# A change to a kernel

A Trainium2 kernel in Tile. Each change is traced through the code before it is run; then its result is given, and at the end why.

## The inputs

The reference program's inputs, by name, type and shape:

~~~text
L0_attn_x: float32 [16, 256, 128]
L0_attn_W_qkv: float32 [128, 384]
L0_attn_ln_gamma: float32 [8]
L0_attn_ln_beta: float32 [8]
L0_attn_W_proj: float32 [128, 128]
L0_attn_b_proj: float32 [128]
L0_ffn_Wqkv: float32 [6, 128, 3072]
L0_ffn_q_scale: float32 [6, 64]
L0_ffn_k_scale: float32 [6, 64]
L0_ffn_Wo: float32 [6, 1024, 128]
L0_ffn_ln_g: float32 [6, 128]
L0_ffn_ln_b: float32 [6, 128]
L0_ffn_W1: float32 [6, 128, 682]
L0_ffn_b1: float32 [6, 682]
L0_ffn_W2: float32 [6, 341, 128]
L0_ffn_b2: float32 [6, 128]
~~~

## The kernel

This version passes the check below.

~~~python
from contextlib import ExitStack
import numpy as np
import concourse.bass as bass
import concourse.tile as tile
from concourse import mybir
from concourse.masks import make_identity
from concourse._compat import with_exitstack
F32 = mybir.dt.float32
FR = mybir.dt.float32r
HP = mybir.dt.float16
BF = mybir.dt.bfloat16
AF = mybir.ActivationFunctionType
ALU = mybir.AluOpType
AX = mybir.AxisListType
PSUM = bass.MemoryType.PSUM
DEPTH = 6
LAYERS = 6
WB = 2
NV = 3
NSUM = 6
LAG_S, LAG_P, LAG_V, LAG_W = 1, 2, 3, 5
AT_P = tuple(c / 6 for c in range(6))
AT_E, AT_V, AT_W, AT_S = (0.2, 0.3), (0.1, 0.45), (0.47,), (0.72,)
AT_F = ((0.86,), (0.06, 0.74, 0.88), (0.03, 0.27, 0.8), (0.1, 0.35))
AT_L = 0.71
SECOND_GATE = 4
LOAD_AT = 6
LOAD_T = 10
SPLIT = (2, 3, 2, 1)
SPLIT0 = (2, 2, 2, 1, 1)
USE = dict(p=0, t=1, w=1, s=2, f=3)
USE_V = (1, 2)
LQ0, LH0, LS0, LO0, LN0 = 2, 4, 6, 7, 9
F0 = (0.3, 0.3, 0.6, 0.4, 0.6, 0.3)
NB = 16
NG = 4
GB = 4
H = 16
EPS = 1e-5
CHUNKS = ((0, 128), (128, 128), (256, 85))
SDIV = 16.0
QPRE = 2.0 / SDIV
KPRE = 4.0
MASK = 1e30
VPRE = 16.0
WOPRE = 64.0
WPRE = 64.0
W1PRE = 32.0
@with_exitstack
def kernel_body(
    ctx: ExitStack,
    tc: tile.TileContext,
    x_in,
    w0,
    g0,
    be0,
    wp0,
    bp0,
    wqkv,
    qsc,
    ksc,
    wo,
    lng,
    lnb,
    w1,
    b1,
    w2,
    b2,
    tabs,
    masks,
    out,
):
    nc = tc.nc
    V, S, G, T = nc.vector, nc.scalar, nc.gpsimd, nc.tensor
    dma = nc.sync.dma_start
    const = ctx.enter_context(tc.tile_pool(name="const", bufs=1))
    dpool = ctx.enter_context(tc.tile_pool(name="dram", bufs=1, space=bass.MemoryType.DRAM))
    ident = const.tile([128, 128], F32, name="ident")
    make_identity(nc, ident)
    onesm = const.tile([128, 128], F32, name="onesm")
    G.memset(onesm, 1.0 / 128.0)
    center = const.tile([128, 128], F32, name="center")
    V.tensor_tensor(center, ident, onesm, ALU.subtract)
    epst = const.tile([128, 1], F32, name="epst")
    G.memset(epst, EPS)
    tiny = const.tile([128, 1], F32, name="tiny")
    G.memset(tiny, 1e-36)
    xg = [const.tile([128, GB, 257], F32, name=f"xg{g}") for g in range(NG)]
    for g in range(NG):
        G.memset(xg[g][64:128, :, 0:1], 0.0)
    r1d = [dpool.tile([128, 8, 128], F32, name=f"r1d{g}") for g in range(NG)]
    wpool = ctx.enter_context(tc.tile_pool(name="wpool", bufs=1))
    w2s = [wpool.tile([128, 3, 128], F32, name=f"w2t{n}") for n in range(2)]
    b1s = [wpool.tile([128, 2, 3], F32, name=f"b1t{n}") for n in range(2)]
    for n in range(2):
        G.memset(w2s[n], 0.0)
        G.memset(b1s[n], 0.0)
    w1s = [wpool.tile([128, 2, 2, 384], HP, name=f"w1hl{n}") for n in range(2)]
    wos = [wpool.tile([128, 2, 8, 128], HP, name=f"wohl{n}") for n in range(2)]
    b2s = [wpool.tile([128, 1], F32, name=f"b2t{n}") for n in range(2)]
    wqs = [[wpool.tile([128, 2, 512], HP, name=f"wqkv{k}_{n}") for n in range(6)] for k in range(2)]
    tqs = {}
    class Tl:
        pass
    last_pe = []
    def here(made):
        if last_pe:
            tc.add_manual_dep(
                made.ins,
                last_pe[0].name,
                mybir.DependencyInfo(mybir.DependencyClass.NoSync, mybir.DependencyReason.DATA),
                reason="plan",
            )
    def fetch(*args):
        here(dma(*args))
    def wraw():
        return wpool.tile([128, 512], F32, name="wraw", bufs=2)
    def halves(dst, raw, by):
        here(S.activation(dst[:, 0], raw, AF.Copy, scale=by))
        here(V.scalar_tensor_tensor(dst[:, 1], raw, by, dst[:, 0], ALU.mult, ALU.subtract))
    def column(dst, src):
        fetch(dst, src.rearrange("(f o) -> f o", o=1))
    class Piece:
        def __init__(self, load, *steps):
            self.load, self.steps = load, steps
    def piece_qkv(i, n):
        h = Tl()
        def load():
            h.raw = wraw()
            fetch(h.raw, wqkv[i][:, n * 512 : n * 512 + 512])
        return Piece(load, lambda: halves(wqs[i % 2][n], h.raw, WPRE))
    def piece_wo(i, hb):
        h = Tl()
        m = slice(hb * 4, hb * 4 + 4)
        def load():
            h.raw = wraw().rearrange("p (m c) -> p m c", c=128)
            fetch(h.raw, wo[i][:, m])
        return Piece(load, lambda: halves(wos[i % 2][:, :, m], h.raw, WOPRE))
    def piece_tq(i):
        h = Tl()
        def load():
            h.tab = wraw().rearrange("p (s j f g d) -> p s j f g d", s=2, j=2, f=2, g=2)
            fetch(h.tab, tabs)
            h.rep = wpool.tile([128, 2, 64], F32, name="rep", bufs=1)
            for s, src in ((0, qsc), (1, ksc)):
                fetch(h.rep[:, s], src[i].partition_broadcast(128))
        def step(s):
            if s == 0:
                tqs[i] = wpool.tile([128, 2, 2, 2, 2, 32], F32, name="tq", bufs=2)
            tq = tqs[i]
            rep = h.rep[:, s].rearrange("p (f o d) -> p f o d", f=2, o=1).to_broadcast([128, 2, 2, 32])
            for pt in range(2):
                here(V.tensor_tensor(tq[:, s, pt], h.tab[:, s, pt], rep, ALU.mult))
        return Piece(load, lambda: step(0), lambda: step(1))
    def piece_w1(i, t, bank, mm):
        h = Tl()
        w1hl, b1t = w1s[i % 2], b1s[i % 2]
        def load():
            h.gb = wpool.tile([128, 2], F32, name="gb", bufs=2)
            column(h.gb[:, 0:1], lng[i])
            column(h.gb[:, 1:2], lnb[i])
            h.raw = wraw()
            G.memset(h.raw[:, 341:384], 0.0)
            fetch(h.raw[:, 0:341], w1[i][:, t * 341 : t * 341 + 341])
            for n, (a, k) in enumerate(CHUNKS):
                column(b1t[0:k, t, n : n + 1], b1[i][t * 341 + a : t * 341 + a + k])
        def shift():
            pm = bank()
            for n in range(3):
                mm(pm[:, n : n + 1], h.raw[:, n * 128 : n * 128 + 128], h.gb[:, 1:2], start=(n == 0), stop=(n == 2))
            V.tensor_tensor(b1t[:, t], b1t[:, t], pm[:, 0:3], ALU.add)
            if t == 0:
                V.tensor_scalar(b1t[:, 0], b1t[:, 0], W1PRE, None, ALU.mult)
            here(V.tensor_scalar(h.raw[:, 0:384], h.raw[:, 0:384], h.gb[:, 0:1], None, ALU.mult))
        def centre():
            pm = bank()
            mm(pm[:, 0:384], center, h.raw[:, 0:384], start=True, stop=True)
            S.copy(h.raw[:, 0:384], pm[:, 0:384])
            halves(w1hl[:, :, t], h.raw[:, 0:384], W1PRE)
        return Piece(load, shift, centre)
    def piece_w2(i):
        w2t = w2s[i % 2]
        def load():
            for n, (a, k) in enumerate(CHUNKS):
                fetch(w2t[0:k, n], w2[i][a : a + k])
            column(b2s[i % 2], b2[i])
        return Piece(load, lambda: here(V.tensor_scalar(w2t, w2t, 1.0 / W1PRE, None, ALU.mult)))
    def weights(i, bank, mm):
        pieces = [piece_qkv(i, n) for n in range(6)] + [piece_wo(i, hb) for hb in range(2)] + [piece_tq(i)]
        pieces += [piece_w1(i, t, bank, mm) for t in range(2)] + [piece_w2(i)]
        pieces[0].load()
        yield
        for k, one in enumerate(pieces):
            for n, step in enumerate(one.steps):
                if n == len(one.steps) - 1 and k + 1 < len(pieces):
                    pieces[k + 1].load()
                step()
                yield
    S.preload_act_table_set("natural_log_exp_and_others")
    def merge(parts):
        todo = []
        for off, n, gen in parts:
            for c in range(n):
                todo.append(((c + off) / n, len(todo), gen))
        for _, _, gen in sorted(todo, key=lambda e: e[:2]):
            next(gen, None)
    def merge_at(parts):
        todo = [(at, k, gen) for k, (places, gen) in enumerate(parts) for at in places]
        for _, _, gen in sorted(todo, key=lambda e: e[:2]):
            next(gen, None)
    def pin(made):
        if last_pe:
            tc.add_manual_dep(
                made.ins,
                last_pe[0].name,
                mybir.DependencyInfo(mybir.DependencyClass.NoSync, mybir.DependencyReason.DATA),
                reason="pin",
            )
        last_pe[:] = [made.ins]
    before, opened = [], []
    def behind(made, *firsts):
        for first in firsts:
            tc.add_manual_dep(
                made.ins,
                first.name,
                mybir.DependencyInfo(mybir.DependencyClass.NoSync, mybir.DependencyReason.DATA),
                reason="table",
            )
    def tab(*args, **how):
        made = S.activation(*args, **how)
        if opened:
            behind(made, opened[-1])
        before.append(made.ins)
    def gelu(*args, first=False, **how):
        made = S.activation(*args, **how)
        if first:
            behind(made, *before)
            del before[:]
        else:
            behind(made, opened[-1])
        opened[:] = [made.ins]
        return made
    def mul(*args, **how):
        pin(T.matmul(*args, **how))
    def flip(*args):
        pin(T.transpose(*args))
    def first_attention(p1, p2, p3, pqp, psp0, pop, pyp, ptp=None):
        ptp = ptp or pyp
        def rsqrt(dst, src, scale):
            if dst.shape[1] != 128:
                S.activation(dst, src, AF.Ln, bias=epst, scale=scale)
                S.activation(dst, dst, AF.Exp, scale=-0.5)
                return
            n = dst.shape[1]
            a = p3.tile([128, n], F32, name=f"rqa{n}")
            b = p3.tile([128, n], F32, name=f"rqb{n}")
            V.tensor_scalar(b, src, scale, EPS, ALU.mult, ALU.add)
            S.activation(a, b, AF.Ln)
            S.activation(a, a, AF.Exp, scale=-0.5)
            V.tensor_tensor(b, b, a, ALU.mult)
            V.tensor_tensor(b, b, a, ALU.mult)
            V.tensor_scalar(b, b, -0.5, 1.5, ALU.mult, ALU.add)
            V.tensor_tensor(dst, b, a, ALU.mult)
        def row_stats(xt, pre):
            mu = p3.tile([128, 4], F32, name=f"{pre}mu")
            rs = p3.tile([128, 4], F32, name=f"{pre}rs")
            sq = p3.tile([128, 128], F32, name="sq0")
            for t in range(4):
                S.activation(sq, xt[:, t], AF.Copy, scale=-1.0 / 128.0, accum_out=mu[:, t : t + 1])
            for t in range(4):
                S.activation(sq, xt[:, t], AF.Square, bias=mu[:, t : t + 1], accum_out=rs[:, t : t + 1])
            rsqrt(rs, rs, 1.0 / 128.0)
            return mu, rs
        U = {}
        class Unit:
            pass
        def load_x(u):
            e = U[u] = Unit()
            e.xt = p3.tile([128, 4, 128], F32, name="xt", bufs=5)
            dma(e.xt, x_in[2 * u : 2 * u + 2].rearrange("b (j t) c -> t (b j) c", j=2))
        w0r = p1.tile([128, 384], F32, name="w0r", bufs=1)
        load_x(0)
        dma(w0r, w0)
        wp = p3.tile([128, 2, 128], F32, name="wp", bufs=1)
        for c in range(2):
            dma(wp[c * 64 : c * 64 + 64], wp0)
        gam = p1.tile([128, 8], F32, name="gam", bufs=1)
        bet = p1.tile([128, 8], F32, name="bet", bufs=1)
        bpt = p3.tile([128, 128], F32, name="bpt", bufs=1)
        dma(gam, g0.partition_broadcast(128))
        dma(bet, be0.partition_broadcast(128))
        dma(bpt, bp0.partition_broadcast(128))
        pm = pqp.tile([128, 512], F32, name="pq")
        T.matmul(pm[:, 0:384], onesm, w0r, start=True, stop=True)
        V.tensor_tensor(w0r, w0r, pm[:, 0:384], ALU.subtract)
        w3 = w0r[:, 0:256].rearrange("p (h d) -> p h d", d=8)
        wm = p1.tile([128, 32], F32, name="wm", bufs=1)
        V.tensor_reduce(wm, w3, AX.X, ALU.add)
        V.tensor_scalar(wm, wm, 0.125, None, ALU.mult)
        V.tensor_tensor(w3, w3, wm.unsqueeze(2).to_broadcast([128, 32, 8]), ALU.subtract)
        w0hl = p1.tile([128, 2, 384], FR, name="w0hl", bufs=1)
        V.tensor_copy(w0hl[:, 0], w0r)
        V.tensor_tensor(w0hl[:, 1], w0r, w0hl[:, 0].bitcast(F32), ALU.subtract)
        NV0 = 12
        v0 = [p3.tile([128, 2, 8, 18], HP, name=f"v0_{t}", bufs=1) for t in range(NV0)]
        for t in range(NV0):
            G.memset(v0[t][:, 0, :, 16:18], 1.0)
            G.memset(v0[t][:, 1, :, 16:18], 0.0)
        def stage_load(u):
            if u:
                load_x(u)
            e = U[u]
            _, e.rs = row_stats(e.xt, "a")
            e.rv = p1.tile([128, 4], F32, name="rv")
            V.tensor_scalar(e.rv, e.rs, VPRE, None, ALU.mult)
            yield
            e.xnt = p1.tile([128, 2, 4, 128], FR, name="xnt")
            pt = ptp.tile([128, 4, 128], F32, name="pt" if ptp is not pyp else "py")
            for t in range(4):
                T.transpose(pt[:, t], e.xt[:, t], ident)
            S.copy(e.xnt[:, 0], pt)
            V.tensor_tensor(e.xnt[:, 1], pt, e.xnt[:, 0].bitcast(F32), ALU.subtract)
            G.tensor_tensor(e.xt, e.xt, bpt.unsqueeze(1).to_broadcast([128, 4, 128]), ALU.add)
            yield
        def stage_qkv(u):
            e = U[u]
            e.qk = p1.tile([128, 4, 256], F32, name="qk")
            for t in range(4):
                pq = pqp.tile([128, 512], F32, name="pq")
                for n, (a, b) in enumerate(((0, 0), (0, 1), (1, 0))):
                    T.matmul(pq[:, 0:384], e.xnt[:, a, t], w0hl[:, b], start=(n == 0), stop=(n == 2))
                S.activation(e.qk[:, t], pq[:, 0:256], AF.Copy, scale=e.rs[:, t : t + 1])
                v = v0[(4 * u + t) % NV0]
                pv = pq[:, 256:384].rearrange("p (m e) -> p m e", m=8)
                rv = e.rv[:, t : t + 1]
                S.activation(v[:, 0, :, 0:16], pv, AF.Copy, scale=rv)
                V.scalar_tensor_tensor(v[:, 1, :, 0:16], pv, rv, v[:, 0, :, 0:16], ALU.mult, ALU.subtract)
                yield
            qk3 = e.qk.rearrange("p t (h d) -> p (t h) d", d=8)
            sq = p1.tile([128, 128, 8], F32, name="sqk")
            S.activation(sq, qk3, AF.Square)
            sm = p1.tile([128, 128], F32, name="sm")
            V.tensor_reduce(sm, sq, AX.X, ALU.add)
            rsqrt(sm, sm, 0.125)
            V.tensor_tensor(qk3, qk3, sm.unsqueeze(2).to_broadcast([128, 128, 8]), ALU.mult)
            G.tensor_tensor(qk3, qk3, gam.unsqueeze(1).to_broadcast([128, 128, 8]), ALU.mult)
            G.tensor_tensor(qk3, qk3, bet.unsqueeze(1).to_broadcast([128, 128, 8]), ALU.add)
            yield
        def stage_heads(u):
            e = U[u]
            e.hl = []
            for s in range(2):
                src = e.qk[:, :, s * 128 : s * 128 + 128].rearrange("p t (h d) -> p t h d", d=8)
                hl = p1.tile([128, 4, 16, 4, 8], HP, name=f"hl{s}")
                for t in range(4):
                    hi, lo = hl[:, t, :, 0], hl[:, t, :, 2 if s else 1]
                    S.copy(hi, src[:, t])
                    G.tensor_tensor(lo, src[:, t], hi, ALU.subtract)
                    if s:
                        V.tensor_copy(hl[:, t, :, 1:4:2], hl[:, t, :, 0:3:2])
                    else:
                        V.tensor_copy(hl[:, t, :, 2:4], hl[:, t, :, 0:2])
                tr = p2.tile([128, 4, 4, 128], HP, name=f"tr{s}")
                nc.sync.dma_start_transpose(
                    tr.rearrange("p t i q -> p (t i) q"), hl.rearrange("p t h a d -> p (t h a d)")
                )
                e.hl.append(tr)
                yield
        def stage_soft(u, n2):
            e = U[u]
            p0 = p2.tile([128, 2, 8, 128], F32, name="p0")
            for n in range(2):
                t = 2 * n2 + n
                for jj in range(2):
                    ps = psp0.tile([128, 4, 2, 64], F32, name="ps")
                    for i in range(4):
                        for c in range(2):
                            cols = slice(64 * c, 64 * c + 64)
                            for vp in range(2):
                                r = slice(64 * jj + 32 * vp, 64 * jj + 32 * vp + 32)
                                T.matmul(
                                    ps[64 * vp : 64 * vp + 64, i, c],
                                    e.hl[0][r, t, i, cols],
                                    e.hl[1][r, t, i, cols],
                                    start=True,
                                    stop=True,
                                )
                    nm = p2.tile([128, 8], F32, name="nm0", bufs=4)
                    psf = ps.rearrange("p i c k -> p (i c) k")
                    V.tensor_reduce(nm, psf, AX.X, ALU.max)
                    V.tensor_tensor(
                        p0[:, n, 4 * jj : 4 * jj + 4].rearrange("p i (c k) -> p (i c) k", c=2),
                        psf,
                        nm.unsqueeze(2).to_broadcast([128, 8, 64]),
                        ALU.subtract,
                    )
                    yield
            e.pt = {}
            for n in range(2):
                pf = p0[:, n]
                S.activation(pf, pf, AF.Exp)
                ph = p2.tile([128, 2, 8, 128], HP, name="ph")
                S.copy(ph[:, 0], pf)
                G.tensor_tensor(ph[:, 1], pf, ph[:, 0], ALU.subtract)
                e.pt[n] = p3.tile([128, 16, 128], HP, name="pt0", bufs=3)
                nc.sync.dma_start_transpose(e.pt[n], ph.rearrange("p l m k -> p (l m k)"))
                yield
        def stage_out(u, n2):
            e = U[u]
            for n in range(2):
                t = 2 * n2 + n
                pt0 = e.pt[n]
                v = v0[(4 * u + t) % NV0]
                o0 = p3.tile([128, 2, 8, 8], F32, name="o0")
                for c in range(2):
                    r = slice(64 * c, 64 * c + 64)
                    po = pop.tile([128, 8, 18], F32, name="po")
                    for gm in range(8):
                        p = gm % 4 * 2 + gm // 4
                        for q, (a, b) in enumerate(((0, 0), (0, 1), (1, 0))):
                            T.matmul(po[:, p], pt0[r, a * 8 + gm], v[r, b, p], start=(q == 0), stop=(q == 2))
                    rc = p3.tile([128, 8], F32, name="rc0")
                    V.reciprocal(rc, po[:, :, 16])
                    for hp in range(2):
                        h = slice(64 * hp, 64 * hp + 64)
                        V.tensor_tensor(
                            o0[h, c],
                            po[h, :, hp * 8 : hp * 8 + 8],
                            rc[h].unsqueeze(2).to_broadcast([64, 8, 8]),
                            ALU.mult,
                        )
                yield
                py = pyp.tile([128, 512], F32, name="py")
                T.transpose(py[:, 0:128], o0.rearrange("p c a b -> p (c a b)"), ident)
                ot0 = p3.tile([128, 128], F32, name="ot0")
                S.copy(ot0, py[:, 0:128])
                py = pyp.tile([128, 512], F32, name="py")
                for c in range(2):
                    r = slice(64 * c, 64 * c + 64)
                    for hp in range(2):
                        T.matmul(
                            py[r, 0:128],
                            ot0[r, hp * 64 : hp * 64 + 64],
                            wp[r, hp],
                            start=(hp == 0),
                            stop=(hp == 1),
                        )
                V.scalar_tensor_tensor(e.xt[:, t], py[:, 0:128], 1.0 / VPRE, e.xt[:, t], ALU.mult, ALU.add)
                yield
        def stage_norm(u):
            e = U[u]
            g, hb = divmod(u, 2)
            dma(r1d[g][:, 4 * hb : 4 * hb + 4], e.xt)
            mu, rs = row_stats(e.xt, "b")
            xn = p3.tile([128, 4, 128], F32, name="xn")
            V.tensor_tensor(mu, mu, rs, ALU.mult)
            for t in range(4):
                S.activation(xn[:, t], e.xt[:, t], AF.Identity, bias=mu[:, t : t + 1], scale=rs[:, t : t + 1])
            yield
            pt = ptp.tile([128, 4, 128], F32, name="pt" if ptp is not pyp else "py")
            for t in range(4):
                T.transpose(pt[:, t], xn[:, t], ident)
            pb = pt.rearrange("p (b j) t -> p b (j t)", j=2)
            S.copy(xg[g][0:64, 2 * hb : 2 * hb + 2, 0:256], pb[0:64])
            S.copy(xg[g][64:128, 2 * hb : 2 * hb + 2, 1:257], pb[64:128])
            yield
        NU = 8
        first_weights = weights(0, lambda: pqp.tile([128, 512], F32, name="pq"), T.matmul)
        for k in range(2 * NU + LN0):
            parts = []
            for lag, step, off, n, stage in (
                (0, 2, F0[0], 2, stage_load),
                (LH0, 2, F0[1], 2, stage_heads),
                (LQ0, 2, F0[2], 5, stage_qkv),
                (LS0, 1, F0[3], 6, stage_soft),
                (LO0, 1, F0[4], 4, stage_out),
                (LN0, 2, F0[5], 2, stage_norm),
            ):
                m, n2 = divmod(k - lag, 2)
                if 0 <= m < NU and (step == 1 or n2 == 0):
                    parts.append((off, n, stage(m, n2) if step == 1 else stage(m)))
            merge(parts)
            if LAYERS and LOAD_AT <= k:
                next(first_weights, None)
        for _ in first_weights:
            pass
    with ExitStack() as st:
        fas = [st.enter_context(tc.tile_pool(name=f"fa{n}", bufs=2)) for n in range(3)]
        fps = [
            st.enter_context(tc.tile_pool(name=f"fp{n}", bufs=k, space=PSUM)) for n, k in enumerate(SPLIT0)
        ]
        first_attention(*fas, *fps)
    banks = [ctx.enter_context(tc.tile_pool(name=f"bank{n}", bufs=k, space=PSUM)) for n, k in enumerate(SPLIT)]
    def bank(kind):
        n = USE.get(kind, kind)
        return banks[n].tile([128, 512], F32, name=f"bank{n}")
    front = ctx.enter_context(tc.tile_pool(name="front", bufs=WB))
    keep = ctx.enter_context(tc.tile_pool(name="keep", bufs=1))
    work = ctx.enter_context(tc.tile_pool(name="work", bufs=WB))
    identh = keep.tile([128, 128], HP, name="identh")
    V.tensor_copy(identh, ident)
    identb = keep.tile([128, 128], BF, name="identb")
    V.tensor_copy(identb, ident)
    maskf = keep.tile([128, 2, 64], F32, name="maskf")
    dma(maskf, masks)
    maskb = keep.tile([128, 2, 64], BF, name="maskb")
    V.tensor_copy(maskb, maskf)
    vbs = [keep.tile([128, 2, 8, 65], F32, name=f"vb{n}") for n in range(NV)]
    for n in range(NV):
        G.memset(vbs[n][:, :, :, 64:65], WPRE / VPRE)
    vw0 = [keep.tile([128, 8, 65], F32, name=f"vw0_{n}") for n in range(4)]
    for n in (0, 2):
        G.memset(vw0[n], 0.0)
    tiles = {}
    total = LAYERS * 32
    def stage_x(t):
        i, r = divmod(t, 32)
        g, r = divmod(r, 8)
        b, j = divmod(r, 2)
        d = tiles[t] = Tl()
        d.t, d.i, d.g, d.b, d.j = t, i, g, b, j
        if j == 0:
            xhl = front.tile([128, 2, 2, 4, 32], HP, name="xhl", bufs=2)
            xb = xg[g][:, b, 0:256].rearrange("p (j w t) -> p j w t", j=2, w=4)[:, :, ::-1]
            S.copy(xhl[:, 0], xb)
            G.tensor_tensor(xhl[:, 1], xb, xhl[:, 0], ALU.subtract)
            d.xhl = xhl.rearrange("p a j s t -> p a j (s t)")
        else:
            d.xhl = tiles[t - 1].xhl
    turns = []
    def turn(k):
        for f in turns[:k]:
            f()
        del turns[:k]
    def turned(src, dst, mb):
        hold = []
        def one(m):
            if m == 0:
                hold.append(bank("t").rearrange("p (m q) -> p m q", q=128))
            flip(hold[0][:, m], src(m), ident)
            if m == 3:
                to = dst
                if isinstance(dst, Tl):
                    if mb == 0:
                        dst.pt = work.tile([128, 8, 128], F32, name="pt", bufs=1)
                    to = dst.pt
                S.copy(to[:, mb * 4 : mb * 4 + 4], hold[0])
        turns.extend((lambda m=m: one(m)) for m in range(4))
    def project(d, n):
        pp = bank("p")
        for q, (a, c) in enumerate(((0, 0), (0, 1), (1, 0))):
            mul(pp, d.xhl[:, a, d.j], wqs[d.i % 2][n][:, c], start=(q == 0), stop=(q == 2))
            turn(2 if q == 1 else 1)
        return pp
    def stage_p(t):
        d = tiles[t]
        tq = tqs[d.i]
        d.nat = {}
        for s in (1, 0):
            r = front.tile([128, 16], F32, name="r", bufs=3)
            mcs = []
            for hb in range(2):
                pp = project(d, 2 * s + hb)
                p4 = pp.rearrange("p (h f d) -> p h f d", f=2, d=32)
                prod = front.tile([128, 8, 2, 2, 32], F32, name="mc", bufs=2)
                V.tensor_tensor(
                    prod,
                    p4.unsqueeze(3).to_broadcast([128, 8, 2, 2, 32]),
                    tq[:, s, d.j].unsqueeze(1).to_broadcast([128, 8, 2, 2, 32]),
                    ALU.mult,
                )
                mc = front.tile([128, 8, 64], F32, name="sum", bufs=NSUM)
                m2 = prod.rearrange("p h f g d -> p h f (g d)")
                sq = front.tile([128, 8, 64], F32, name="sq")
                S.activation(sq, pp.rearrange("p (h d) -> p h d", d=64), AF.Square)
                V.tensor_reduce(r[:, hb * 8 : hb * 8 + 8], sq, AX.X, ALU.add)
                G.tensor_tensor(mc, m2[:, :, 0], m2[:, :, 1], ALU.add)
                mcs.append(mc)
                if hb == 0:
                    yield
            tab(r, r, AF.Ln, bias=tiny)
            tab(r, r, AF.Exp, scale=-0.5)
            G.tensor_scalar(r, r, 1e12 / WPRE, None, ALU.min)
            for hb in range(2):
                mc = mcs[hb]
                rb = r[:, hb * 8 : hb * 8 + 8]
                G.tensor_tensor(mc, mc, rb.unsqueeze(2).to_broadcast([128, 8, 64]), ALU.mult)
            d.nat[s] = mcs
            yield
        d.vb = vb = vbs[t % NV]
        for hb in range(2):
            pp = project(d, 4 + hb)
            S.copy(
                vb[:, :, hb * 4 : hb * 4 + 4, 0:64],
                pp.rearrange("p (m a d) -> p a m d", a=2, d=64),
            )
            if hb == 0:
                yield
        d.v31 = work.tile([128, 8, 65], F32, name="v31", bufs=3)
        d.vw2 = work.tile([128, 8, 65], F32, name="vw2", bufs=3)
        d.vw0 = vw0[t % 4]
        dma(d.v31[64:128], vb[0:64, 1])
        dma(d.v31[0:64], vb[64:128, 0])
        for a in range(2):
            dma(d.vw2[64 * a : 64 * a + 64], vb[32:96, a])
            dma(d.vw0[64 * a : 64 * a + 32], vb[96:128, a])
            if d.j:
                dma(d.vw0[64 * a + 32 : 64 * a + 64], tiles[t - 1].vb[0:32, a])
        yield
    def line_up(t):
        if 0 <= t - LAG_S < total:
            d = tiles[t - LAG_S]
            d.kt = front.tile([128, 8, 128], F32, name="kt", bufs=3)
            d.qt = front.tile([128, 8, 128], F32, name="qt", bufs=2)
            for s, dst in ((1, d.kt), (0, d.qt)):
                for hb in range(2):
                    nat = d.nat[s][hb].rearrange("p (m a) d -> p m (a d)", a=2)
                    turned(lambda m, nat=nat: nat[:, m], dst, hb)
        if 0 <= t - LAG_P < total:
            d = tiles[t - LAG_P]
            for mb in range(2):
                turned(lambda m, mb=mb: d.p[:, mb * 4 + m].rearrange("p a k -> p (a k)"), d, mb)
    def stage_s(t):
        d = tiles[t]
        pss = []
        for a in range(2):
            ps = bank("s").rearrange("p (m k) -> p m k", k=64)
            mul(
                ps,
                identb,
                maskb[:, d.j].unsqueeze(1).to_broadcast([128, 8, 64]),
                start=True,
                stop=False,
                skip_group_check=True,
            )
            pss.append(ps)
        for m in range(8):
            for s in range(4):
                for a in range(2):
                    r = slice(64 * a, 64 * a + 64)
                    q = slice(32 * s, 32 * s + 32)
                    n = 2 if s < 3 else 1
                    mul(
                        pss[a][q, m, 0 : 32 * n],
                        d.qt[r, m, q],
                        d.kt[r, m, 32 * s : 32 * s + 32 * n],
                        start=False,
                        stop=False,
                        skip_group_check=True,
                    )
                if s == 3 and d.j:
                    for a in range(2):
                        r = slice(64 * a, 64 * a + 64)
                        mul(
                            pss[a][q, m, 32:64],
                            d.qt[r, m, q],
                            tiles[t - 1].kt[r, m, 0:32],
                            start=False,
                            stop=False,
                            skip_group_check=True,
                        )
        nms = []
        for a in range(2):
            nm = work.tile([128, 8], HP, name="nm", bufs=4)
            V.tensor_reduce(nm, pss[a], AX.X, ALU.max, negate=True)
            nms.append(nm)
        d.scores = pss, nms
        yield
    def stage_e(t):
        d = tiles[t]
        pss, nms = d.scores
        d.p = work.tile([128, 8, 2, 64], F32, name="p", bufs=1)
        for a in range(2):
            mul(
                pss[a],
                identh,
                nms[a].unsqueeze(2).to_broadcast([128, 8, 64]),
                start=False,
                stop=True,
                skip_group_check=True,
            )
            tab(d.p[:, :, a], pss[a], AF.Exp, scale=SDIV)
            yield
    def drain():
        for c in range(6):
            if len(turns) > 4 * (5 - c):
                turn(4)
            yield
    def stage_v(t):
        d = tiles[t]
        ohl = work.tile([128, 2, 8, 2, 64], HP, name="ohl", bufs=2)
        vv = {
            (0, 0): d.vb[:, 0],
            (2, 1): d.vb[:, 1],
            (0, 1): d.v31,
            (2, 0): d.v31,
            (1, 0): d.vw2,
            (1, 1): d.vw2,
            (3, 0): d.vw0,
            (3, 1): d.vw0,
        }
        for mb in range(2):
            po = [bank(USE_V[mb])[:, 0:260].rearrange("p (m d) -> p m d", d=65) for a in range(2)]
            for m in range(4):
                for s in range(4):
                    for a in range(2):
                        r = slice(64 * a, 64 * a + 64)
                        q = slice(32 * s, 32 * s + 32)
                        mm = mb * 4 + m
                        mul(po[a][q, m], d.pt[r, mm, q], vv[s, a][r, mm], start=True, stop=True)
            of = work.tile([128, 4, 2, 64], F32, name="of", bufs=2)
            for a in range(2):
                rc = work.tile([128, 4], F32, name="rc", bufs=4)
                V.reciprocal(rc, po[a][:, :, 64])
                V.tensor_tensor(
                    of[:, :, a], po[a][:, :, 0:64], rc.unsqueeze(2).to_broadcast([128, 4, 64]), ALU.mult
                )
            h = slice(mb * 4, mb * 4 + 4)
            S.copy(ohl[:, 0, h], of)
            G.tensor_tensor(ohl[:, 1, h], of, ohl[:, 0, h], ALU.subtract)
            if mb:
                d.ot = work.tile([128, 2, 8, 128], HP, name="ot", bufs=2)
                nc.sync.dma_start_transpose(
                    d.ot.rearrange("p l m q -> p (l m) q"), ohl.rearrange("p l m a d -> p (l m a d)")
                )
            yield
    def stage_w(t):
        d = tiles[t]
        py = bank("w")
        n = 0
        for m in range(8):
            for l, e in ((0, 0), (0, 1), (1, 0)):
                mul(py[:, 0:128], wos[d.i % 2][:, e, m], d.ot[:, l, m], start=(n == 0), stop=(n == 23))
                n += 1
        yv = py[:, 0:128].rearrange("p (s t) -> p s t", t=32)
        for a in range(2):
            r = slice(64 * a, 64 * a + 64)
            c0 = 128 * d.j + a
            xv = xg[d.g][r, d.b, c0 : c0 + 128].rearrange("p (w t) -> p w t", t=32)[:, ::-1]
            V.scalar_tensor_tensor(xv, yv[r], 1.0 / (VPRE * WOPRE), xv, ALU.mult, ALU.add)
        yield
    def emit_out(b, nb):
        g, k = divmod(b, GB)
        n = 2 * nb
        pool, name, bufs = (front, "sum", NSUM) if b >= NB - 2 else (work, "of", 2)
        r1 = pool.tile([128, 4, 128], F32, name=name, bufs=bufs)[:, 0:n]
        dma(r1, r1d[g][:, 2 * k : 2 * k + n])
        pool, name, bufs = (front, "sum", NSUM) if b >= NB - 2 else (work, "gt", 1)
        yt = pool.tile([128, 12 if name == "gt" else 4, 128], F32, name=name, bufs=bufs)[:, 0:n]
        for a in range(2):
            r = slice(64 * a, 64 * a + 64)
            pm = bank("p")[:, 0:256].rearrange("p (t c) -> p t c", c=64)[:, 0:n]
            for t in range(n):
                c0 = t % 2 * 128 + a
                flip(pm[:, t], xg[g][r, k + t // 2, c0 : c0 + 128], ident[r, r])
            V.tensor_tensor(yt[:, :, r], pm, r1[:, :, r], ALU.add)
        dma(out[b : b + nb].rearrange("b (j t) c -> t (b j) c", j=2), yt)
    def stage_f(i, b, nb):
        last = i == LAYERS - 1
        final = b + nb == NB
        b1t, w2t, b2t = b1s[i % 2], w2s[i % 2], b2s[i % 2]
        w = 256 * nb
        turn = []
        def psum():
            turn.append(0)
            kind = "ptsf"[len(turn) % 4] if last and final else "t" if len(turn) == SECOND_GATE else "f"
            return bank(kind)[:, 0:w]
        g, k = divmod(b, GB)
        xhl = work.tile([128, 2, 512], HP, name="xnhl", bufs=1)[:, :, 0:w]
        gt = work.tile([128, 3, 512], F32, name="gt", bufs=1)[:, :, 0:w]
        xf = gt[:, 1]
        src, sq = xg[g][:, k : k + nb, 0:256], gt[:, 0]
        pm = psum()
        mul(pm.rearrange("p (b t) -> p b t", b=nb), center, src, start=True, stop=True)
        S.activation(sq, pm, AF.Square)
        yield
        pm = psum()
        mul(pm, onesm, sq, start=True, stop=True)
        tab(sq, pm, AF.Ln, bias=epst)
        tab(sq, sq, AF.Exp, scale=-0.5)
        V.tensor_tensor(
            xf.rearrange("p (b t) -> p b t", b=nb), src, sq.rearrange("p (b t) -> p b t", b=nb), ALU.mult
        )
        S.copy(xhl[:, 0], xf)
        V.tensor_tensor(xhl[:, 1], xf, xhl[:, 0], ALU.subtract)
        yield
        def proj(t, n):
            pm = psum()
            for q, (a, c) in enumerate(((0, 0), (0, 1), (1, 0))):
                mul(pm, w1s[i % 2][:, c, t, n * 128 : n * 128 + 128], xhl[:, a], start=(q == 0), stop=(q == 2))
            return pm
        for n in range(3):
            pm = proj(1, n)
            gi = gelu(
                gt[:, n], pm, AF.Gelu, first=(n == 0), bias=b1t[:, 1, n : n + 1], scale=1.0 / W1PRE
            )
            if n == 2 and not (last and final):
                with tc.issue_after(gi.ins), tc.high_priority():
                    S.preload_act_table_set("natural_log_exp_and_others")
            yield
        for n in range(3):
            pm = proj(0, n)
            V.scalar_tensor_tensor(gt[:, n], pm, b1t[:, 0, n : n + 1], gt[:, n], ALU.add, ALU.mult)
            yield
        pm = psum()
        for n in range(3):
            mul(pm, w2t[:, n], gt[:, n], start=(n == 0), stop=(n == 2))
        yv = pm.rearrange("p (b t) -> p b t", b=nb)
        for a in range(2):
            r = slice(64 * a, 64 * a + 64)
            xv = xg[g][r, k : k + nb, a : a + 256]
            V.scalar_tensor_tensor(xv, yv[r], b2t[r], xv, ALU.add, ALU.add)
        if last:
            emit_out(b, nb)
        yield
    ffn = load = None
    for t in range(total + LAG_W if LAYERS else 0):
        if t == 0:
            stage_x(0)
        if t + 1 < total:
            stage_x(t + 1)
        line_up(t)
        parts = []
        if t >= total:
            parts.append((AT_P, drain()))
        for lag, places, stage in (
            (0, AT_P, stage_p),
            (LAG_P, AT_E, stage_e),
            (LAG_V, AT_V, stage_v),
            (LAG_W, AT_W if t < total + 3 else (0.05,), stage_w),
            (LAG_S, AT_S, stage_s),
        ):
            if 0 <= t - lag < total:
                parts.append((places, stage(t - lag)))
        f = t - LAG_W - 3
        if f == total - 4:
            parts.append(([0.3 + c / 13 for c in range(9)], stage_f(LAYERS - 1, NB - 2, 2)))
        elif 0 <= f < total - 4:
            if f % 4 == 0:
                ffn = stage_f(f // 32, f // 4 % 8 * 2, 2)
            parts.append((AT_F[f % 4] if f < total - 7 else AT_P, ffn))
        if t < total and t // 32 + 1 < LAYERS and t % 32 >= LOAD_T and t % 4 != 1:
            if t % 32 == LOAD_T:
                load = weights(t // 32 + 1, lambda: bank("f"), mul)
            parts.append(((AT_L,), load))
        merge_at(parts)
    if not LAYERS:
        for hg in range(2 * NG):
            emit_out(2 * hg, 2)
def _constants():
    f = np.float32
    half = np.arange(0, 64, 2, dtype=f)
    inv_freq = (f(1.0) / np.power(f(10000.0), (half / f(64)).astype(f))).astype(f)
    t = np.arange(256, dtype=f)
    ang = (t[:, None] * inv_freq[None, :]).astype(f)
    cos = np.cos(ang.astype(np.float64))
    sin = np.sin(ang.astype(np.float64))
    base = ((half + f(0.4 * 64)) / f(1.4 * 64)).astype(f).astype(np.float64)
    power = ((t - 128) / 16).astype(np.float64)
    scale = base[None, :] ** power[:, None]
    tabs = np.zeros((128, 2, 2, 2, 2, 32), f)
    order = np.concatenate([np.arange(32 * w, 32 * w + 32) for w in (3, 2, 1, 0)])
    for pt in range(2):
        rows = pt * 128 + order
        for s in range(2):
            m = scale[rows] * QPRE if s == 0 else KPRE / scale[rows]
            tabs[:, s, pt, 0, 0] = tabs[:, s, pt, 1, 1] = cos[rows] * m
            tabs[:, s, pt, 0, 1] = sin[rows] * m
            tabs[:, s, pt, 1, 0] = -sin[rows] * m
    i = np.arange(32)[:, None]
    k = np.arange(32)[None, :]
    both = np.concatenate([k > i, k < i], 1)
    first = np.concatenate([k > i, k < 32 + 0 * i], 1)
    masks = np.stack([np.concatenate([both] * 3 + [last]) for last in (first, both)], 1)
    return {"tabs": tabs, "masks": np.where(masks, -MASK, 0.0).astype(f)}
_INS = [
    "L0_attn_x",
    "L0_attn_W_qkv",
    "L0_attn_ln_gamma",
    "L0_attn_ln_beta",
    "L0_attn_W_proj",
    "L0_attn_b_proj",
    "L0_ffn_Wqkv",
    "L0_ffn_q_scale",
    "L0_ffn_k_scale",
    "L0_ffn_Wo",
    "L0_ffn_ln_g",
    "L0_ffn_ln_b",
    "L0_ffn_W1",
    "L0_ffn_b1",
    "L0_ffn_W2",
    "L0_ffn_b2",
]
_OUTS = [((16, 256, 128), "float32")]
def kernel(**inputs):
    import concourse.bacc as _bacc
    from concourse.bass_utils import run_bass_kernel_spmd as _run
    nc = _bacc.Bacc("TRN2", target_bir_lowering=False, num_devices=1)
    arrays, args = {}, []
    def add(name, a):
        a = np.ascontiguousarray(a)
        arrays[name] = a
        args.append(nc.dram_tensor(name, a.shape, mybir.dt.from_np(a.dtype), kind="ExternalInput").ap())
    for name in _INS:
        a = np.asarray(inputs[name])
        if name == "L0_attn_W_proj":
            a = a.reshape(8, 2, 8, 128).transpose(0, 2, 1, 3).reshape(64, 2, 128)
        if name == "L0_ffn_Wo":
            a = a.reshape(DEPTH, 8, 128, 128).transpose(0, 2, 1, 3)
        add(f"in_{name}_dram", a)
    for name, a in _constants().items():
        add(f"const_{name}_dram", a)
    for i, (shape, dtype) in enumerate(_OUTS):
        dt = mybir.dt.from_np(np.dtype(dtype))
        args.append(nc.dram_tensor(f"out_{i}_dram", shape, dt, kind="ExternalOutput").ap())
    with tile.TileContext(nc, schedule_with_timeline_sim=True) as tc:
        kernel_body(tc, *args)
    r = _run(nc, [arrays], core_ids=[0])
    got = tuple(r.results[0][f"out_{i}_dram"] for i in range(len(_OUTS)))
    return got[0]
~~~

## The check

Each version is built for the chip and then run in the instruction-level simulator with its race detector on. The run must end, and the outputs must be finite and agree with the reference within bounds. A version can fail by a data race, a semaphore race, a deadlock, NaN or inf, wrong values, a read of memory that it has not written, or a refusal by the build. The simulator fills memory that was never written with NaN and refuses most reads of bytes that still belong to an earlier tile. Tile gives a tile its slot at its first write; tiles of one tag take their slots in the order in which the code first writes them, while other ready work may be reordered; a deadlock over slots is found when the kernel is built.

## Change 1, to the kernel above

~~~diff
--- before.py
+++ after.py
@@ -27,7 +27,7 @@
 LOAD_AT = 6
 LOAD_T = 10
 SPLIT = (2, 3, 2, 1)
-SPLIT0 = (2, 2, 2, 1, 1)
+SPLIT0 = (2, 2, 1, 1, 1)
 USE = dict(p=0, t=1, w=1, s=2, f=3)
 USE_V = (1, 2)
 LQ0, LH0, LS0, LO0, LN0 = 2, 4, 6, 7, 9
@@ -77,6 +77,8 @@
     dpool = ctx.enter_context(tc.tile_pool(name="dram", bufs=1, space=bass.MemoryType.DRAM))
     ident = const.tile([128, 128], F32, name="ident")
     make_identity(nc, ident)
+    identh = const.tile([128, 128], HP, name="identh")
+    V.tensor_copy(identh, ident)
     onesm = const.tile([128, 128], F32, name="onesm")
     G.memset(onesm, 1.0 / 128.0)
     center = const.tile([128, 128], F32, name="center")
@@ -254,19 +256,19 @@
             n = dst.shape[1]
             a = p3.tile([128, n], F32, name=f"rqa{n}")
             b = p3.tile([128, n], F32, name=f"rqb{n}")
-            V.tensor_scalar(b, src, scale, EPS, ALU.mult, ALU.add)
+            G.tensor_scalar(b, src, scale, EPS, ALU.mult, ALU.add)
             S.activation(a, b, AF.Ln)
             S.activation(a, a, AF.Exp, scale=-0.5)
-            V.tensor_tensor(b, b, a, ALU.mult)
-            V.tensor_tensor(b, b, a, ALU.mult)
-            V.tensor_scalar(b, b, -0.5, 1.5, ALU.mult, ALU.add)
-            V.tensor_tensor(dst, b, a, ALU.mult)
+            G.tensor_tensor(b, b, a, ALU.mult)
+            G.tensor_tensor(b, b, a, ALU.mult)
+            G.tensor_scalar(b, b, -0.5, 1.5, ALU.mult, ALU.add)
+            G.tensor_tensor(dst, b, a, ALU.mult)
         def row_stats(xt, pre):
             mu = p3.tile([128, 4], F32, name=f"{pre}mu")
             rs = p3.tile([128, 4], F32, name=f"{pre}rs")
             sq = p3.tile([128, 128], F32, name="sq0")
-            for t in range(4):
-                S.activation(sq, xt[:, t], AF.Copy, scale=-1.0 / 128.0, accum_out=mu[:, t : t + 1])
+            V.tensor_reduce(mu, xt, AX.X, ALU.add)
+            G.tensor_scalar(mu, mu, -1.0 / 128.0, None, ALU.mult)
             for t in range(4):
                 S.activation(sq, xt[:, t], AF.Square, bias=mu[:, t : t + 1], accum_out=rs[:, t : t + 1])
             rsqrt(rs, rs, 1.0 / 128.0)
@@ -290,6 +292,8 @@
         dma(gam, g0.partition_broadcast(128))
         dma(bet, be0.partition_broadcast(128))
         dma(bpt, bp0.partition_broadcast(128))
+        for g in (gam, bet):
+            G.tensor_scalar(g, g, SDIV**-0.5, None, ALU.mult)
         pm = pqp.tile([128, 512], F32, name="pq")
         T.matmul(pm[:, 0:384], onesm, w0r, start=True, stop=True)
         V.tensor_tensor(w0r, w0r, pm[:, 0:384], ALU.subtract)
@@ -312,7 +316,7 @@
             e = U[u]
             _, e.rs = row_stats(e.xt, "a")
             e.rv = p1.tile([128, 4], F32, name="rv")
-            V.tensor_scalar(e.rv, e.rs, VPRE, None, ALU.mult)
+            G.tensor_scalar(e.rv, e.rs, VPRE, None, ALU.mult)
             yield
             e.xnt = p1.tile([128, 2, 4, 128], FR, name="xnt")
             pt = ptp.tile([128, 4, 128], F32, name="pt" if ptp is not pyp else "py")
@@ -352,14 +356,11 @@
             for s in range(2):
                 src = e.qk[:, :, s * 128 : s * 128 + 128].rearrange("p t (h d) -> p t h d", d=8)
                 hl = p1.tile([128, 4, 16, 4, 8], HP, name=f"hl{s}")
+                hi, lo = (slice(0, 2), slice(2, 4)) if s else (slice(0, 3, 2), slice(1, 4, 2))
                 for t in range(4):
-                    hi, lo = hl[:, t, :, 0], hl[:, t, :, 2 if s else 1]
-                    S.copy(hi, src[:, t])
-                    G.tensor_tensor(lo, src[:, t], hi, ALU.subtract)
-                    if s:
-                        V.tensor_copy(hl[:, t, :, 1:4:2], hl[:, t, :, 0:3:2])
-                    else:
-                        V.tensor_copy(hl[:, t, :, 2:4], hl[:, t, :, 0:2])
+                    two = src[:, t].unsqueeze(2).to_broadcast([128, 16, 2, 8])
+                    S.copy(hl[:, t, :, hi], two)
+                    G.tensor_tensor(hl[:, t, :, lo], two, hl[:, t, :, hi], ALU.subtract)
                 tr = p2.tile([128, 4, 4, 128], HP, name=f"tr{s}")
                 nc.sync.dma_start_transpose(
                     tr.rearrange("p t i q -> p (t i) q"), hl.rearrange("p t h a d -> p (t h a d)")
@@ -382,25 +383,33 @@
                                     ps[64 * vp : 64 * vp + 64, i, c],
                                     e.hl[0][r, t, i, cols],
                                     e.hl[1][r, t, i, cols],
-                                    start=True,
-                                    stop=True,
+                                    start=(i == 0 and c == 0),
+                                    stop=False,
+                                    skip_group_check=True,
                                 )
-                    nm = p2.tile([128, 8], F32, name="nm0", bufs=4)
+                    nm = p2.tile([128, 8], HP, name="nm0", bufs=4)
                     psf = ps.rearrange("p i c k -> p (i c) k")
-                    V.tensor_reduce(nm, psf, AX.X, ALU.max)
-                    V.tensor_tensor(
+                    V.tensor_reduce(nm, psf, AX.X, ALU.max, negate=True)
+                    T.matmul(
+                        psf,
+                        identh,
+                        nm.unsqueeze(2).to_broadcast([128, 8, 64]),
+                        start=False,
+                        stop=True,
+                        skip_group_check=True,
+                    )
+                    S.activation(
                         p0[:, n, 4 * jj : 4 * jj + 4].rearrange("p i (c k) -> p (i c) k", c=2),
                         psf,
-                        nm.unsqueeze(2).to_broadcast([128, 8, 64]),
-                        ALU.subtract,
+                        AF.Exp,
+                        scale=SDIV,
                     )
                     yield
             e.pt = {}
             for n in range(2):
                 pf = p0[:, n]
-                S.activation(pf, pf, AF.Exp)
                 ph = p2.tile([128, 2, 8, 128], HP, name="ph")
-                S.copy(ph[:, 0], pf)
+                V.tensor_copy(ph[:, 0], pf)
                 G.tensor_tensor(ph[:, 1], pf, ph[:, 0], ALU.subtract)
                 e.pt[n] = p3.tile([128, 16, 128], HP, name="pt0", bufs=3)
                 nc.sync.dma_start_transpose(e.pt[n], ph.rearrange("p l m k -> p (l m k)"))
@@ -412,23 +421,24 @@
                 pt0 = e.pt[n]
                 v = v0[(4 * u + t) % NV0]
                 o0 = p3.tile([128, 2, 8, 8], F32, name="o0")
+                both = pop.tile([128, 2, 512], F32, name="po")
+                po = both[:, :, 0:144].rearrange("p c (m e) -> p c m e", e=18)
                 for c in range(2):
                     r = slice(64 * c, 64 * c + 64)
-                    po = pop.tile([128, 8, 18], F32, name="po")
                     for gm in range(8):
                         p = gm % 4 * 2 + gm // 4
                         for q, (a, b) in enumerate(((0, 0), (0, 1), (1, 0))):
-                            T.matmul(po[:, p], pt0[r, a * 8 + gm], v[r, b, p], start=(q == 0), stop=(q == 2))
-                    rc = p3.tile([128, 8], F32, name="rc0")
-                    V.reciprocal(rc, po[:, :, 16])
-                    for hp in range(2):
-                        h = slice(64 * hp, 64 * hp + 64)
-                        V.tensor_tensor(
-                            o0[h, c],
-                            po[h, :, hp * 8 : hp * 8 + 8],
-                            rc[h].unsqueeze(2).to_broadcast([64, 8, 8]),
-                            ALU.mult,
-                        )
+                            T.matmul(po[:, c, p], pt0[r, a * 8 + gm], v[r, b, p], start=(q == 0), stop=(q == 2))
+                rc = p3.tile([128, 2, 8], F32, name="rc0")
+                V.reciprocal(rc, po[:, :, :, 16])
+                for hp in range(2):
+                    h = slice(64 * hp, 64 * hp + 64)
+                    V.tensor_tensor(
+                        o0[h],
+                        po[h, :, :, hp * 8 : hp * 8 + 8],
+                        rc[h].unsqueeze(3).to_broadcast([64, 2, 8, 8]),
+                        ALU.mult,
+                    )
                 yield
                 py = pyp.tile([128, 512], F32, name="py")
                 T.transpose(py[:, 0:128], o0.rearrange("p c a b -> p (c a b)"), ident)
@@ -497,8 +507,6 @@
     front = ctx.enter_context(tc.tile_pool(name="front", bufs=WB))
     keep = ctx.enter_context(tc.tile_pool(name="keep", bufs=1))
     work = ctx.enter_context(tc.tile_pool(name="work", bufs=WB))
-    identh = keep.tile([128, 128], HP, name="identh")
-    V.tensor_copy(identh, ident)
     identb = keep.tile([128, 128], BF, name="identb")
     V.tensor_copy(identb, ident)
     maskf = keep.tile([128, 2, 64], F32, name="maskf")
~~~

### Trace

1. The hunks, in the diff's order.
- `SPLIT0` goes from (2, 2, 2, 1, 1) to (2, 2, 1, 1, 1): pool `pop` has one buffer.
- `identh` moves from `keep` to `const`, 256 bytes per partition.
- `rsqrt` at n = 128 does its arithmetic on `G`, over `a`, `b`, `src`, `dst`.
- `row_stats` computes `mu` by a `V.tensor_reduce` and a `G.tensor_scalar`.
- `gam` and `bet` are scaled in place by `SDIV**-0.5`.
- `e.rv` is computed on `G`.
- `stage_heads` writes both copies of hi and of lo through broadcast sources.
- `stage_soft`: `start` only at i = c = 0, a fp16 negated maximum, an identity matmul adding it, Exp straight from PSUM, and the fp16 copy on `V`.
- `stage_out`: one `po` tile [128, 2, 512], a joint reciprocal and joint multiplies.
- The old `identh` lines go.

2. PSUM space. `po` is now 2 × 512 × 4 = 4096 bytes, two banks, one buffer. The pools take 2 + 2 + 1·2 + 1 + 1 = 8 banks, exactly the eight there are. `both[:, c, 0:144]` starts at byte 0 or 2048 of the tile, so each c keeps to its own bank: the last write is p = 7, columns 126 to 143. No matmul crosses a bank. This fits.

3. SBUF in the first phase, roughly. `const` has about 18.3 KB (xg 16448, three squares 1536, `identh` 256). `wpool` has about 48.7 KB. fa0 has about 47 KB (xnt, qk, sqk 8192 each, hl0 and hl1 16384, w0hl 3072). fa1 has 41 KB (tr 16384, p0 16384, ph 8192). fa2 has about 40 KB. The sum is near 195 KB against about 213 KB usable, so 256 more bytes matter nowhere. In the second phase the move is neutral.

4. Is `identh` written before its first read, under a name both users see? `V.tensor_copy(identh, ident)` follows `make_identity`, at the top of `kernel_body`. `first_attention` and `stage_e` read it by closure, and `const` lives to the end. Closed.

5. `rsqrt` on `G`. `sm`, `rqa128` and `rqb128` are SBUF, so the rule that GpSimd cannot touch PSUM is kept. The arithmetic is b = src·scale + EPS, a = b^-0.5, b·a·a, then −0.5·b + 1.5, times a: the same Newton step. The operations are elementwise, so each reads the partitions that the same core wrote, and the ordering, among them and against `S`, comes from tracked tile accesses.

6. `row_stats`. `xt` is [128, 4, 128]; reducing X gives [128, 4], the shape of `mu`. Times −1/128 it is the negated mean, as the accumulated Copy gave. The Square with `bias=mu[:, t : t + 1]` then reads a written tile. `stage_norm` multiplies `mu` by `rs` for its bias, sign unchanged. `e.rv` reads SBUF `e.rs`. Sound.

7. Does the loop variable `g` in `for g in (gam, bet)` spoil a later use? It is local to `first_attention`; `stage_norm` sets its own by `g, hb = divmod(u, 2)`, and no other nested stage reads g. Each scaling comes after its load and before any `stage_qkv` use. The factor is 16^-0.5 = 0.25 on both terms, for q and k alike, so scores are 1/16 of before; Exp with `scale=SDIV` restores 16.

8. `stage_heads` layout. For s = 0 the old code made slots [hi, lo, hi, lo]: 0, 1, then `2:4` from `0:2`. The new code writes hi to `slice(0, 3, 2)` = 0, 2 and lo to `slice(1, 4, 2)` = 1, 3. For s = 1 the old one had hi at 0, lo at 2, copied to 1 and 3: [hi, hi, lo, lo]. The new slices 0:2 and 2:4 agree. Shapes: `src[:, t]` [128, 16, 8] becomes [128, 16, 2, 8], matching `hl[:, t, :, hi]`, with three free dims. All four slots are filled before the transpose. lo reads hi in its own positions, after `S.copy`. The values are a quarter as large, so lo is near 6e-5 for unit q and may be fp16 subnormal; the spacing of 6e-8 leaves a score error near 1e-6 after the factor 16. Small.

9. Written bits in `stage_soft`. `ps` is 4·2·64 = 512 fp32, one bank. First trip, i = 0, c = 0: vp = 0 has start on partitions 0–63, clearing quadrants 0 and 1, and vp = 1 has start on 64–127, clearing quadrants 2 and 3. Does the second start erase the first's bits? The Trainium skill, in its PSUM page, puts the zero region at the bank times the quadrants written, so no. Next, c = 1 writes columns 64–127 without start; the bits there are clear, so it overwrites and sets. A middle trip (i = 2, c = 0) writes columns 256–319 likewise; the last (i = 3, c = 1) columns 448–511. Each element is written once. The identity matmul then finds all 512 bits set in all four quadrants and adds. A reused slot starts again with a clear at i = c = 0, so stale bits do no harm.

10. Row tiles. vp = 0 and vp = 1 use different row groups of the array in one bank, but separate quadrants, as the collision rule requires. The identity matmul uses all rows and waits for the reduce that reads all the previous results, so no tile write is in flight beside it.

11. The order V, PE, S on one bank: the reduce reads `psf` and writes `nm`; the matmul reads `nm` and writes `psf`; `S.activation` reads `psf`. Each is a tracked dependency on the same tile. Can the reduce read before the group is closed? The PSUM page says that hardware allows a synchronised read of a partial sum in mid-group, and the score matmuls here carry `skip_group_check=True`.

12. Value of the shift. `identh.T @ nm` gives −max/16 rounded to fp16. Normalised eight-wide q and k give scores of order 8, hence 0.5 after scaling, rounding near 2e-4 at most, exp factor within 1.004. Every key of a row has the same factor and the ones column of `v0` carries it too, so division removes it. No overflow. A fp16 output of a max loses no accumulation; whether the builder objects to it as low precision is answered by its being a selection, not a sum. Both matmul operands are fp16.

13. The probabilities. Both jj of both n are exponentiated in `p0` before `V.tensor_copy(ph[:, 0], pf)`: for n = 0 halves 0:4 and 4:8 are written in the first two trips. The removed in-place Exp has no reader left without its result.

14. `stage_out`. `po[:, c, p]` is [128, 18], each p closed by q = 0, 1, 2 before the next start in that bank, so a later clear hurts no open group. c = 0 and c = 1 use row tiles 0 and 64 and separate banks. `V.reciprocal(rc, po[:, :, :, 16])` is [128, 2, 8] over elements all written. `o0[h]` [64, 2, 8, 8], the `po` slice and `rc[h].unsqueeze(3)` broadcast agree, with three free dims and only one PSUM tensor input. Old `o0[h, c]` maps to the same place.

15. Does one `po` buffer deadlock? The second tile's matmuls wait for the reciprocal and two multiplies of the first. Those need only the first's matmuls, plus `rc0` and `o0` slots released by the earlier transpose into `py`. `py`, single as before, is released by `S.copy` or the `scalar_tensor_tensor`. No edge leads back to a later `po`, so only overlap is lost.

16. Weighing. No place leads to a failure. The riskiest new access is the identity matmul accumulating over eight partial regions opened by only two starts; `start=(i == 0 and c == 0)`, issued for each vp over its own quadrants, closes it. Residual risk lies in the fp16 low parts and a builder check on the new patterns. The forecast is that the version passes.

Verdict before the run: it passes the check (chance of passing: 90 in 100).

### Result

The version passed the check. It also gave the right result on a Trainium2 chip.

## Why change 1 passed

A near version failed with a data race:

~~~text
PsumBankConflict: PSUM bank conflict (core 0): PE WRITE(po_595) and the earlier PE WRITE(po_595) both use PSUM bank 4, partitions 0-31, and nothing orders them: the earlier instruction is PE instruction #367 and engine PE is only synchronized with PE instructions through #267. PSUM collision: two Tensor Engine matmuls from different row tiles (stationary operands at SBUF partitions 0 and 64, tiling mode 64x128) write the same PSUM bank quadrant (partitions 0-127 and 0-127) without ordering. The PE array runs different row tiles of one tiling mode concurrently; on trn2 this is NRT error 1004 (PSUM_COLLISION) at 4 or more fp32 columns per matmul and silently wrong sums at 1-2 columns.
[cut]
~~~

From that version to this one:

~~~diff
--- before.py
+++ after.py
@@ -28,5 +28,5 @@
 LOAD_T = 10
 SPLIT = (2, 3, 2, 1)
-SPLIT0 = (2, 2, 2, 1, 1)
+SPLIT0 = (2, 2, 1, 1, 1)
 USE = dict(p=0, t=1, w=1, s=2, f=3)
 USE_V = (1, 2)
@@ -384,5 +384,5 @@
                                     e.hl[0][r, t, i, cols],
                                     e.hl[1][r, t, i, cols],
-                                    start=True,
+                                    start=(i == 0 and c == 0),
                                     stop=False,
                                     skip_group_check=True,
@@ -422,5 +422,6 @@
                 v = v0[(4 * u + t) % NV0]
                 o0 = p3.tile([128, 2, 8, 8], F32, name="o0")
-                po = pop.tile([128, 2, 8, 18], F32, name="po")
+                both = pop.tile([128, 2, 512], F32, name="po")
+                po = both[:, :, 0:144].rearrange("p c (m e) -> p c m e", e=18)
                 for c in range(2):
                     r = slice(64 * c, 64 * c + 64)
~~~

The easiest place to break was `stage_out`. It writes both c halves into one `po` tile from stationary rows `slice(64 * c, 64 * c + 64)`, which are row tiles 0 and 64, and each output covers all 128 partitions. The Trainium skill (PSUM) says that different row tiles may not write one bank and quadrant at once; the message states the same rule.

In the near version, `po = pop.tile([128, 2, 8, 18], F32, name="po")` holds 288 fp32, 1152 bytes, in one bank. The message names two PE writes of `po_595` in bank 4 with stationary operands at partitions 0 and 64. That matches the c = 0 and c = 1 matmuls.

Here `both = pop.tile([128, 2, 512], F32, name="po")` puts 2048 bytes between the halves, so each c has its own bank. Before the change, each c took its own one-bank `po` tile, which gave the same separation. Two banks per tile is also why `SPLIT0` allows one buffer: 2 + 2 + 2 + 1 + 1 = 8 banks, where two buffers would need 10. Reuse of the slot waits for the V reads of the earlier tile. The chip also gave the right result.

The trace in hindsight. The forecast was right. Step 14 decided it: "row tiles 0 and 64 and separate banks", with step 2 placing the halves at bytes 0 and 2048. Step 9 separately closed the accumulation bits.

Step 3 is false in "`wpool` has about 48.7 KB". The large tiles alone are 3072 + 6144 + 8192 + 24576 + 4096 + 512 + 4096 = 50688 bytes, about 50.7 KB. The total is then near 197 KB and still fits.

Step 15 is wrong in a detail: the transpose into `py` reads `o0` only, so it releases the `o0` slot, while the `rc0` slot is released by the two multiplies that read `rc`. Neither release depends on a later `po`, so the conclusion stands.

Step 12 rested on a guess that the builder accepts a fp16 maximum; the build settles this. The result also settles the slot doubt of step 15 and, for the tested inputs, the precision doubts of steps 8 and 12.

To carry over. When matmuls from different row tiles are merged into one PSUM tile, compute the byte offset of each part and check that row tiles sharing output quadrants land in different banks, then recount the eight banks with the pool's buffers.
